# A change to a kernel

A Trainium2 kernel in raw Bass. Each change is traced through the code before it is run; then its result is given, and at the end why.

## The inputs

From the reference program:

~~~python
kernel_name = 'mk_seq_preln_d2_jaxref_r8_c04eb5'
~~~

The reference program's inputs, by name, type and shape:

~~~text
L0_attn_hidden_states: float32 [8, 512, 128]
L0_attn_W_qkv: float32 [2048, 128]
L0_attn_conv_w: float32 [2048, 1, 4]
L0_attn_W_z: float32 [1024, 128]
L0_attn_W_b: float32 [16, 128]
L0_attn_W_a: float32 [16, 128]
L0_attn_dt_bias: float32 [16]
L0_attn_A_log: float32 [16]
L0_attn_norm_weight: float32 [64]
L0_attn_W_out: float32 [128, 1024]
L0_ffn_gate_w: float32 [15, 128]
L0_ffn_fc1_w: float32 [15, 256, 128]
L0_ffn_fc1_b: float32 [15, 256]
L0_ffn_geglu_mult: float32 [15, 128]
L0_ffn_fc2_w: float32 [15, 128, 128]
L0_ffn_fc2_b: float32 [15, 128]
L0_ffn_s_fc1_w: float32 [512, 128]
L0_ffn_s_fc1_b: float32 [512]
L0_ffn_s_geglu_mult: float32 [256]
L0_ffn_s_fc2_w: float32 [128, 256]
L0_ffn_s_fc2_b: float32 [128]
L1_attn_Wq: float32 [128, 128]
L1_attn_bq: float32 [128]
L1_attn_Wk: float32 [128, 128]
L1_attn_bk: float32 [128]
L1_attn_Wv: float32 [128, 128]
L1_attn_bv: float32 [128]
L1_attn_Wo: float32 [128, 128]
L1_attn_bo: float32 [128]
L1_ffn_router_prob: float32 [4, 256, 4]
L1_ffn_norm_w: float32 [128]
L1_ffn_norm_b: float32 [128]
L1_ffn_q_w: float32 [128, 128]
L1_ffn_q_b: float32 [128]
L1_ffn_k_w: float32 [128, 128]
L1_ffn_k_b: float32 [128]
L1_ffn_v_w: float32 [128, 128]
L1_ffn_v_b: float32 [128]
L1_ffn_o_w: float32 [128, 128]
L1_ffn_o_b: float32 [128]
~~~

## The kernel

This version passes the check below. Parts that the changes do not touch are left out, as marked.

~~~python
from contextlib import ExitStack
import numpy as np
import concourse.bass as bass
from concourse import mybir
F32 = mybir.dt.float32
BF16 = mybir.dt.bfloat16
ALU = mybir.AluOpType
ACT = mybir.ActivationFunctionType
AX = mybir.AxisListType.X
B, S, D = 8, 512, 128
C = 64
NC = S // C
# ... lines 13 to 24 left out
BASE = 8
LEVELS = [8, 16, 32]
def columns():
    widths = dict(
# ... lines 29 to 32 left out
        ident=128, mean=128, masks=128 * len(LEVELS), same8=128, blk8=8, blk16=16, diag8=64, delta8=8, identc=64, half=2, sel=32, onehot=256,
        lneps=1, lneps2=1, rmseps=1, pads=5)
    at, n = {}, 0
    for name, w in widths.items():
        at[name] = (n, w)
        n += w
    return at, n
def build(nc, x_in, pack, out):
    at, npack = columns()
    with ExitStack() as ctx:
        def sb(name, shape, dt=F32):
            return ctx.enter_context(nc.sbuf_tensor(name, shape, dt))
        class Signal:
            def __init__(self, name, per, credit=0):
                self.sem, self.per, self.credit = ctx.enter_context(nc.semaphore(name)), per, credit
            def at(self, i, k):
                return i * self.per + (k + self.credit)
        W = sb("W", [128, npack])
        def w(name, lo=0, hi=None, p0=0, p1=128):
            o, n = at[name]
            return W[p0:p1, o + lo:o + (n if hi is None else hi)]
# ... lines 54 to 87 left out
        Bn = sb("arenaB", [128, 35 * 512])
# ... lines 89 to 92 left out
        Kbd, Qbd, Ktok = ([take(1).rearrange("a (p t) -> a p t", p=4) for _ in range(2)] for _ in range(3))
# ... lines 94 to 98 left out
        d1, EGc, R, Y, Yd, Ot, hq, St, Lc = (take(1) for _ in range(9))
# ... lines 100 to 102 left out
        An = sb("An", [128, 8, BASE, BASE + 1])
        X8 = sb("X8", [128, 8, BASE + 1])
        Xd = sb("Xd", [128, 8, BASE])
        prod = sb("prod", [128, 8, BASE])
# ... lines 107 to 114 left out
        ybuf = [k.rearrange("a p t -> a (p t)") for k in Kbd + Qbd]
# ... lines 116 to 144 left out
        ps = [ctx.enter_context(nc.psum_tensor(f"bank{i}", [128, 512], F32)) for i in range(8)]
# ... lines 146 to 150 left out
        part_d = nc.dram_tensor("parts_scratch", [6, 128, S], BF16, kind="Internal").ap()
# ... lines 152 to 166 left out
        tc_mm, tc_ok = Signal("tokcols_mm", 1), Signal("tokcols_ready", 1)
        s0, bd0 = Signal("state_zero", 1), Signal("blocks_zeroed", 2)
        c_cp = Signal("chunk_copied", 7)
        eg_cp = Signal("chunk_decays_copied", 1)
        c_d1 = Signal("chunk_beta_diag", 1)
        kq_mm, kt_mm, vt_mm, z_mm = (Signal(n, 1, 1) for n in ("kq_mm", "ktok_mm", "vtok_mm", "z_mm"))
        e_ok = Signal("decay_ready", 1, 1)
        lc_ok, p_dve = Signal("l_compact", 1), Signal("p_ready", 2)
        lt_ok = Signal("lt_ready", 2)
        m8_ok = Signal("l_blocks", 3)
        a8_mm, a8_ev = Signal("l_blocks_spread", 1), Signal("l_blocks_ready", 1)
        x8_ok, z8_ok = Signal("substitution", 2 * (BASE - 1)), Signal("z8_ready", 1)
        kv_ev = Signal("ktok_vtok_ready", 2)
# ... lines 180 to 186 stand in the diff
        o_mm, o_dve = Signal("o_mm", 2), Signal("o_dve", 4, 4)
        s_mm, s_dve = Signal("state_mm", 1), Signal("state_dve", 2, 2)
        hq_ok, var_ok = Signal("h_squared", NC), Signal("var_ready", NC)
        n_sd, n_rs = Signal("rms_sqrt", 1), Signal("rms_recip", 1)
        hn_ok, ot_mm, ot_ev = Signal("h_normed", NC), Signal("o_turned", NC), Signal("o_turned_ready", NC)
        op_mm = Signal("out_proj", 1)
        xr = Signal("x_updated", 3)
        gt_mm, gt_act, gt_dve = Signal("gate_mm", 1), Signal("gate_exp", 1), Signal("gate_dve", 18)
        ct_mm = Signal("comb_turned", 1)
        cb_dma, cb_in = Signal("comb_stored", 16), [Signal(f"comb_in{k}", 16) for k in range(3)]
        f1_mm, f_act, f_dve = (Signal(n, NE) for n in ("fc1_mm", "gelu_ready", "hidden_ready"))
        f_pool = Signal("weighted", E)
        f2_mm = Signal("fc2_mm", NE)
        a_mm, a_dve, a_act = Signal("attn_proj_mm", 3), Signal("attn_split", 12), Signal("attn_v", 1)
        a_wr, b_wr = ([Signal(f"{l}_part{i}_stored", 16) for i in range(6)] for l in "ab")
# ... lines 202 to 219 left out
        def hold(eng):
            eng.sem_inc(passed.sem, 1)
        def spread(eng, b, t, split, wrote, sent, dst, width):
# ... lines 223 to 226 left out
            for part in range(3):
                eng.wait_ge(wrote[3 * t + part].sem, wrote[3 * t + part].at(b, 16))
                src = part_d[3 * t + part, :, :].rearrange("(g x) t -> x g t", x=width)
                for i in range(6):
                    if order[i] == part:
                        eng.dma_start(dst[width * i:width * i + width, :, :], src).then_inc(sent.sem, 16)
        @block.sync
        def _(sp):
# ... lines 235 to 252 left out
            def sequence(b, follow):
# ... lines 254 to 256 left out
                else:
                    sp.wait_ge(xr.sem, xr.at(b, 1))
                    sp.sem_inc(x_in_s.sem, 16)
# ... lines 260 to 283 left out
            sp.sem_inc(y_out.sem, y_out.credit)
# ... lines 285 to 291 left out
        def _(pe):
# ... lines 293 to 300 left out
            def spread_scale(b, i):
                pe.wait_ge(ln_dve.sem, ln_dve.at(b, 3 * i + 2))
                for k in range(2 if i == NLN - 1 else 1):
                    for t in range(4):
                        mm = pe.matmul(ps[LN_BANK[i] + 1 - k][:, 128 * t:128 * t + 128],
                                       sd[:, k, t:t + 1].broadcast_to([128, 128]), w("ident"), start=True, stop=True)
                mm.then_inc(ln_pe.sem, 1)
            def layer_norm(b, i):
                mean(b, i)
                variance(b, i)
                spread_scale(b, i)
            def gates_in(b):
                pe.wait_ge(ln_dve.sem, ln_dve.at(b, 3))
                pe.matmul(ps[6][0:48, :], w("wab"), xn[:, :], start=True, stop=True).then_inc(ab_mm.sem, 1)
            def qkv(b, t):
                if t >= 4:
                    pe.wait_ge(taps.sem, taps.at(b, 6 * ((t - 4) // 2) + 5 + t % 2))
                pe.matmul(ps[t % 4][:, :], w("wqkv", 128 * t, 128 * t + 128), xn[:, :],
                          start=True, stop=True).then_inc(qkv_mm.sem, 1)
            pe.wait_ge(pack_in.sem, 32)
            pe.wait_ge(setup.sem, SETUP)
            for sig in (qs_mm, kq_mm, kt_mm, vt_mm, z_mm, x_mm):
                pe.sem_inc(sig.sem, sig.credit)
            pe.sem_inc(a_r.sem, 4)
            pe.sem_inc(a_s.sem, 8)
            pe.wait_ge(x_in_s.sem, x_in_s.at(0, 16))
            layer_norm(0, 0)
            gates_in(0)
            for t in range(4):
                qkv(0, t)
            with pe.Fori(0, B) as b:
                for t in range(4, NT):
                    qkv(b, t)
                    if t == 8:
                        pe.wait_ge(g_dve.sem, g_dve.at(b, 17))
                        for c in range(NC):
                            for e in range(2):
                                mm = pe.matmul(ps[7][64 * e:64 * e + 64, 16 * c:16 * c + 16],
                                               RT[:, C * c:C * c + C], w("sel", 16 * e, 16 * e + 16),
# ... lines 340 to 368 stand in the diff
                        if q % 4 == 3:
                            mm.then_inc(t8_mm.sem, 1)
                    pe.wait_ge(lt_ok.sem, lt_ok.at(n, 2))
                    for k, s in enumerate(LEVELS):
                        for h in range(2):
                            pe.wait_ge(t_ev.sem, t_ev.at(n, 2 * k + h + 1))
# ... lines 375 to 384 stand in the diff
                                pe.wait_ge(z_ev.sem, z_ev.at(n, 2 * k + h - 1))
                            if s < LEVELS[-1]:
                                for q in range(4 * h, 4 * h + 4):
                                    pe.matmul(pair(6, q), Z[:, q, :], Wm[:, q, :], start=True, stop=True)
                            for q in range(4 * h, 4 * h + 4):
                                mm = pe.matmul(pair(0, q), Wm[:, q, :], Z[:, q, :], start=True, stop=True)
                            mm.then_inc(tz_mm.sem, 1)
                def state_in(n, par):
                    pe.wait_ge(s_dve.sem, s_dve.at(n - 1, 2))
                    pe.wait_ge(s0.sem, s0.at(b, 1))
                    for p in range(4):
                        mm = pe.matmul(ps[2][:, 128 * p:128 * p + 128], Kbd[par][:, p, :],
                                       St[:, 128 * p:128 * p + 128], start=True, stop=True)
                    mm.then_inc(ks_mm.sem, 1)
                    pe.wait_ge(sz_ok.sem, sz_ok.at(n, 1))
                    for p in range(4):
                        mm = pe.matmul(ps[3][:, 128 * p:128 * p + 128], Qbd[par][:, p, :],
                                       St[:, 128 * p:128 * p + 128], start=True, stop=True)
                    mm.then_inc(qs_mm.sem, 1)
                def solve(n):
                    pe.wait_ge(r_dve.sem, r_dve.at(n, 2))
                    pe.wait_ge(z_ev.sem, z_ev.at(n, 6))
                    for q in range(8):
                        mm = pe.matmul(pair(4, q), Z[:, q, :], R[:, 128 * (q // 2):128 * (q // 2) + 128],
# ... lines 409 to 415 stand in the diff
                                       start=True, stop=True)
                        if q % 4 == 3:
                            mm.then_inc(o_mm.sem, 1)
                    pe.wait_ge(yd_ok.sem, yd_ok.at(n, 1))
                    for p in range(4):
# ... lines 421 to 448 stand in the diff
                        pe.wait_ge(ot_ev.sem, ot_ev.at(b, c - 1))
                    for p in range(4):
                        mm = pe.transpose(ps[2 + c % 2][:, 128 * p:128 * p + 128], Hall[:, c, 128 * p:128 * p + 128],
                                          w("ident"))
                    mm.then_inc(ot_mm.sem, 1)
                pe.wait_ge(ot_ev.sem, ot_ev.at(b, NC))
                for k in range(8):
                    mm = pe.matmul(ps[4][:, :], w("wout", 128 * k, 128 * k + 128), oT[:, k, :],
                                   start=(k == 0), stop=(k == 7))
                mm.then_inc(op_mm.sem, 1)
                pe.wait_ge(xr.sem, xr.at(b, 1))
                layer_norm(b, 1)
# ... lines 461 to 490 left out
                for t in range(4):
                    mm = pe.transpose(ps[6][0:E, 128 * t:128 * t + 128], lg[:, t, 0:E], w("ident"))
# ... lines 493 to 562 left out
                pe.transpose(ps[7][0:32, 0:128], mq[:, :], w("ident")).then_inc(b_tr.sem, 1)
# ... lines 564 to 599 left out
        def _(sc):
# ... lines 601 to 621 left out
            def gate_decay(b):
                sc.wait_ge(g_dve.sem, g_dve.at(b, 12))
                sc.activation(EG[0:16, :], tna[0:16, :], ACT.Exp, scale=-1.0).then_inc(g_act.sem, 1)
            def first_tap(b, t):
                sc.wait_ge(qkv_mm.sem, qkv_mm.at(b, t + 1))
                if t >= 4:
                    sc.wait_ge(conv.sem, conv.at(b, t - 3))
                sc.activation(ybuf[t % 4], ps[t % 4][:, :], ACT.Identity,
                              scale=w("convw", KSZ * t + 3, KSZ * t + 4)).then_inc(tap0.sem, 1)
            sc.wait_ge(pack_in.sem, 32)
            sc.wait_ge(setup.sem, SETUP - 1)
            sc.activation(expA[:, :], expA[:, :], ACT.Exp).then_inc(setup.sem, 1)
# ... lines 634 to 639 stand in the diff
            gate_log(0)
            gate_decay(0)
            first_tap(0, 0)
            first_tap(0, 1)
            with sc.Fori(0, B) as b:
                for t in range(0, NT, 2):
                    for t1 in (t, t + 1):
                        if t + 2 < NT:
                            first_tap(b, t1 + 2)
                    for t1 in (t, t + 1):
                        sc.wait_ge(taps.sem, taps.at(b, 3 * t + 5 + t1 % 2))
                        dst = QT[:, t1, :] if t < 4 else KT[:, t1 - 4, :] if t < 8 else VT[:, t1 - 8, :]
# ... lines 652 to 658 stand in the diff
                    sc.wait_ge(vt_mm.sem, vt_mm.at(n, 1))
                    sc.activation(Vtok[par], ps[1][:, :], ACT.Copy).then_inc(kv_ev.sem, 1)
# ... lines 661 to 667 stand in the diff
                        src = ps[4 + h][:, :].rearrange("a (p r q) -> a p r q", p=2, r=2)
                        for r in range(2):
                            ev = sc.activation(
                                Y[:, 256 * h:256 * h + 256].rearrange("a (p r v) -> a p r v", p=2, r=2)[:, :, r, :],
# ... lines 672 to 683 stand in the diff
                                sc.activation(T[:, 4 * h:4 * h + 4, :].rearrange("a q t -> a (q t)"),
# ... lines 685 to 705 stand in the diff
                    if c >= 2:
                        sc.wait_ge(var_ok.sem, var_ok.at(b, c - 1))
                    sc.activation((hq, Ot2)[c % 2], Hall[:, c, :], ACT.Square).then_inc(hq_ok.sem, 1)
                sc.wait_ge(var_ok.sem, var_ok.at(b, NC))
                sc.activation(rstd[:, :, :], var[:, :, :], ACT.Sqrt, bias=w("rmseps"), scale=1.0 / 64).then_inc(n_sd.sem, 1)
                for c in range(NC):
                    sc.wait_ge(ot_mm.sem, ot_mm.at(b, c + 1))
                    sc.activation(oT[:, :, C * c:C * c + C],
                                  ps[2 + c % 2][:, :].rearrange("a (k t) -> a k t", k=8), ACT.Copy).then_inc(ot_ev.sem, 1)
                layer_norm(b, 1)
                sc.wait_ge(gt_dve.sem, gt_dve.at(b, 3))
                sc.activation(lg[:, :, 0:E], lg[:, :, 0:E], ACT.Exp).then_inc(gt_act.sem, 1)
# ... lines 718 to 739 left out
                sc.activation(mrow[:, :], ps[7][0:32, 0:128], ACT.Copy, scale=-1.0).then_inc(b_row.sem, 1)
# ... lines 741 to 759 left out
        def _(ve):
# ... lines 761 to 786 left out
            ve.tensor_copy(An[:, :, :, 0], w("delta8").unsqueeze(1).broadcast_to([128, 8, BASE])).then_inc(setup.sem, 1)
            ve.wait_ge(setup.sem, SETUP)
            ve.sem_inc(e_ok.sem, 1)
            ve.sem_inc(o_dve.sem, 4)
            ve.sem_inc(s_dve.sem, 2)
            ve.sem_inc(fin.sem, 3)
# ... lines 793 to 849 left out
            with ve.Fori(0, B) as b:
                for t in range(2, NT, 2):
                    conv_pair(b, t)
                ve.wait_ge(tc_mm.sem, tc_mm.at(b, 1))
                ve.tensor_copy(tc[:, :, :, :].rearrange("a c q n -> a (c q n)"), ps[7][:, 0:NC * 16]).then_inc(tc_ok.sem, 1)
                ve.wait_ge(eg_dma.sem, eg_dma.at(b, 48))
                ve.wait_ge(gl_dma.sem, gl_dma.at(b, 48))
                ve.memset(St, 0.0).then_inc(s0.sem, 1)
                def v3(t):
                    return t.rearrange("a (q v) -> a q v", q=8)
                def gamma(c):
                    return tc[:, bass.ds(c, 1), 0, :].rearrange("a c q -> a (c q)").unsqueeze(2).broadcast_to([128, 8, 64])
                def decays(n, par):
                    ve.wait_ge(c_d1.sem, c_d1.at(n, 1))
                    ve.tensor_tensor_scan(Ec[par], EGc, d1, 0.0, ALU.mult, ALU.add).then_inc(e_ok.sem, 1)
# ... lines 865 to 871 stand in the diff
                def blocks(n):
                    ve.wait_ge(lc_ok.sem, lc_ok.at(n, 1))
                    ve.tensor_tensor(M8.rearrange("a (q i k) -> a q k i", q=8, i=BASE),
                                     Lc.rearrange("a (q k i) -> a q k i", q=8, i=BASE),
                                     w("blk8").unsqueeze(1).unsqueeze(3).broadcast_to([128, 8, 8, BASE]),
                                     ALU.mult).then_inc(m8_ok.sem, 1)
                    ve.wait_ge(m8_ok.sem, m8_ok.at(n, 1))
                    ve.tensor_reduce(Xd[:, :, :].rearrange("a q i -> a (q i)"), M8.rearrange("a (q k) -> a q k", k=8), AX,
                                     ALU.add).then_inc(m8_ok.sem, 1)
                    ve.wait_ge(m8_ok.sem, m8_ok.at(n, 2))
                    ve.tensor_tensor(rhs8.rearrange("a (q i j) -> a q i j", q=8, i=BASE),
                                     Xd[:, :, :].unsqueeze(3).broadcast_to([128, 8, BASE, BASE]),
                                     w("diag8").rearrange("a (i j) -> a i j", i=BASE).unsqueeze(1).broadcast_to(
                                         [128, 8, BASE, BASE]), ALU.mult).then_inc(m8_ok.sem, 1)
                def substitute(n):
                    ve.wait_ge(a8_ev.sem, a8_ev.at(n, 1))
                    for i in range(1, BASE):
                        if i > 1:
                            ve.wait_ge(x8_ok.sem, x8_ok.at(n, 2 * i - 2))
                        ve.tensor_tensor(prod[:, :, 0:i + 1], An[:, :, i, 0:i + 1], X8[:, :, 0:i + 1],
                                         ALU.mult).then_inc(x8_ok.sem, 1)
                        ve.wait_ge(x8_ok.sem, x8_ok.at(n, 2 * i - 1))
                        ve.tensor_reduce(X8[:, :, i + 1], prod[:, :, 0:i + 1], AX, ALU.add).then_inc(x8_ok.sem, 1)
                    ve.wait_ge(x8_ok.sem, x8_ok.at(n, 2 * (BASE - 1)))
                    ve.tensor_tensor(Z[:, :, :].rearrange("a q (k i) -> a q k i", i=BASE),
                                     X8[:, :, 1:BASE + 1].unsqueeze(2).broadcast_to([128, 8, 16, BASE]),
                                     w("blk16").unsqueeze(1).unsqueeze(3).broadcast_to([128, 8, 16, BASE]),
                                     ALU.mult).then_inc(z8_ok.sem, 1)
                def within(n, par):
# ... lines 901 to 907 stand in the diff
                            Ec[par][rows, :].rearrange("a (p r t) -> a p r t", p=4, r=2), ALU.mult).then_inc(p_dve.sem, 1)
                def level(n, k):
                    mask = w("masks", 128 * k, 128 * k + 128).unsqueeze(1).broadcast_to([128, 4, 128])
                    for h in range(2):
                        ve.wait_ge(x_mm.sem, x_mm.at(n, 2 * k + h + 1))
                        ve.tensor_tensor(Wm[:, 4 * h:4 * h + 4, :], ps[4 + h][:, :].rearrange("a (q t) -> a q t", q=4),
                                         mask, ALU.mult).then_inc(w_ev.sem, 1)
                def residual(n, c, par):
                    ve.wait_ge(ks_mm.sem, ks_mm.at(n, 1))
                    ve.tensor_tensor(v3(R), v3(ps[2][:, :]), gamma(c), ALU.mult).then_inc(r_dve.sem, 1)
                    ve.wait_ge(r_dve.sem, r_dve.at(n, 1))
                    ve.wait_ge(kv_ev.sem, kv_ev.at(n, 2))
                    ve.tensor_tensor(R, Vtok[par], R, ALU.subtract).then_inc(r_dve.sem, 1)
                def outer(n, c):
                    ve.wait_ge(qs_mm.sem, qs_mm.at(n, 1))
                    ve.tensor_tensor(v3(Ot), v3(ps[3][:, :]), gamma(c), ALU.mult).then_inc(o_dve.sem, 1)
                def last_decay(n, par):
                    ve.wait_ge(y_ev.sem, y_ev.at(n, 2))
                    ve.tensor_tensor(v3(Yd), v3(Y), v3(Ec[par])[:, :, 63:64].broadcast_to([128, 8, 64]),
                                     ALU.mult).then_inc(yd_ok.sem, 1)
                def new_state(n, c):
                    glast = glB[:, :, bass.ds(c, 1)].broadcast_to([128, 8, 64])
                    ve.tensor_tensor(v3(St), v3(St), glast, ALU.mult).then_inc(s_dve.sem, 1)
# ... lines 931 to 937 stand in the diff
                            ov = Ot[:, 256 * h:256 * h + 256].rearrange("a (p r v) -> a p r v", p=2, r=2)[:, :, r, :]
                            src = ps[6 + h][:, :].rearrange("a (p r q) -> a p r q", p=2, r=2)[:, :, r, 64 * r:64 * r + 64]
# ... lines 940 to 979 stand in the diff
                                     ALU.add).then_inc(var_ok.sem, 1)
                ve.wait_ge(n_sd.sem, n_sd.at(b, 1))
                ve.reciprocal(rstd[:, :, :], rstd[:, :, :]).then_inc(n_rs.sem, 1)
                ve.wait_ge(n_rs.sem, n_rs.at(b, 1))
                for c in range(NC):
                    hv = Hall[:, c, :].rearrange("a (q v) -> a q v", q=8)
                    ve.tensor_tensor(hv, hv, rstd[:, c, :].unsqueeze(2).broadcast_to([128, 8, 64]),
                                     ALU.mult).then_inc(hn_ok.sem, 1)
                ve.wait_ge(op_mm.sem, op_mm.at(b, 1))
                ve.wait_ge(y_out.sem, y_out.at(b - 1, 16))
                ve.tensor_tensor(x[:, :], x0[:, :], ps[4][:, :], ALU.add).then_inc(xr.sem, 1)
                layer_norm(b, 1)
# ... lines 992 to 1007 left out
                hold(ve)
# ... lines 1009 to 1017 left out
                hold(ve)
# ... lines 1019 to 1054 left out
                def split(sig, k0, src, parts):
                    ve.tensor_copy(parts[0], src).then_inc(sig.sem, 1)
                    ve.wait_ge(sig.sem, sig.at(b, k0 + 1))
                    ve.tensor_tensor(r1, src, parts[0], ALU.subtract).then_inc(sig.sem, 1)
                    ve.wait_ge(sig.sem, sig.at(b, k0 + 2))
                    ve.tensor_copy(parts[1], r1).then_inc(sig.sem, 1)
                    ve.wait_ge(sig.sem, sig.at(b, k0 + 3))
                    ve.tensor_tensor(r1, r1, parts[1], ALU.subtract).then_inc(sig.sem, 1)
                    ve.wait_ge(sig.sem, sig.at(b, k0 + 4))
                    ve.tensor_copy(parts[2], r1).then_inc(sig.sem, 1)
                    ve.wait_ge(sig.sem, sig.at(b, k0 + 5))
                def project(sig_mm, sig, bank, bias, k0, dst, parts, scale):
                    ve.tensor_scalar(dst, ps[bank][:, :], bias, scale, ALU.add, ALU.mult).then_inc(sig.sem, 1)
                    ve.wait_ge(sig.sem, sig.at(b, k0 + 1))
                    split(sig, k0 + 1, dst, parts)
# ... lines 1070 to 1073 left out
                hold(ve)
# ... lines 1075 to 1147 left out
        def _(po):
            po.wait_ge(pack_in.sem, 32)
            with po.Fori(0, B) as b:
                po.wait_ge(fin.sem, fin.at(b - 1, 3))
                hold(po)
                po.memset(P[0], 0.0).then_inc(bd0.sem, 1)
                po.memset(P[1], 0.0).then_inc(bd0.sem, 1)
                half = w("half").unsqueeze(1).unsqueeze(3)
                def copies(n, c, par):
                    tok = bass.ds(c * C, C)
                    po.wait_ge(eg_dma.sem, eg_dma.at(b, 48))
                    po.wait_ge(tc_ok.sem, tc_ok.at(b, 1))
                    po.wait_ge(e_ok.sem, e_ok.at(n - 1, 1))
                    hold(po)
                    po.tensor_copy(EGc.rearrange("a (q t) -> a q t", q=8), egB[:, :, tok]).then_inc(eg_cp.sem, 1)
                    po.tensor_tensor(d1.rearrange("a (q t) -> a q t", q=8),
                                     w("identc").unsqueeze(1).broadcast_to([128, 8, C]),
                                     tc[:, bass.ds(c, 1), 1, :].rearrange("a c q -> a (c q)").unsqueeze(2).broadcast_to([128, 8, C]),
                                     ALU.mult).then_inc(c_d1.sem, 1)
# ... lines 1167 to 1174 stand in the diff
                                         src[:, :, tok].unsqueeze(2).broadcast_to([128, 4, 2, C]),
# ... lines 1176 to 1181 stand in the diff
                def triangle(n):
                    po.wait_ge(lc_ok.sem, lc_ok.at(n, 1))
                    po.wait_ge(x_mm.sem, x_mm.at(n - 1, 6))
                    hold(po)
                    po.tensor_tensor(LT[:, :, :].rearrange("a q (e t) -> a q e t", e=2),
                                     Lc.rearrange("a (q t) -> a q t", q=8).unsqueeze(2).broadcast_to([128, 8, 2, C]),
                                     half.broadcast_to([128, 8, 2, C]), ALU.mult).then_inc(lt_ok.sem, 1)
                    po.wait_ge(lt_ok.sem, lt_ok.at(n, 1))
                    hold(po)
                    po.affine_select(out=LT, in_=LT, compare_op=ALU.not_equal, fill=1.0, base=0,
# ... lines 1192 to 1203 stand in the diff
                    po.wait_ge(f_dve.sem, f_dve.at(b, j + 1))
                    third = cb_in[(j - 2) // 5]
                    po.wait_ge(third.sem, third.at(b, 16))
                    if j >= 5:
                        po.wait_ge(f2_mm.sem, f2_mm.at(b, j - 2))
                    po.tensor_tensor(act[j % 3], hid[j % 3], combB[:, j - 2, :], ALU.mult).then_inc(f_pool.sem, 1)
                po.wait_ge(f2_mm.sem, f2_mm.at(b, NE))
                hold(po)
                po.memset(zero[:, 0:16], 0.0).then_inc(zero_ok.sem, 1)
                po.wait_ge(zero_ok.sem, zero_ok.at(b, 1))
                hold(po)
                with po.Fori(0, H1 // 2) as e2:
                    n = b * (H1 // 2) + e2
                    for i in range(2):
                        po.wait_ge(a_dma.sem, a_dma.at(b, 12 * 16))
                        po.wait_ge(a_s.sem, a_s.at(n, 4 * i - 4))
                        hold(po)
# ... lines 1221 to 1225 left out
                hold(po)
                po.memset(Vflat, 0.0).then_inc(b_pool.sem, 1)
                po.wait_ge(b_pool.sem, b_pool.at(b, 1))
                hold(po)
# ... lines 1230 to 1233 left out
                hold(po)
                po.memset(KH[96:97, :, :], 1.0).then_inc(b_pool.sem, 1)
                po.wait_ge(b_pool.sem, b_pool.at(b, 3))
                hold(po)
def _head_order():
    return [(2 * p + e) * 2 + r for e in range(2) for p in range(4) for r in range(2)]
def pack_inputs(i):
# ... lines 1241 to 1275 left out
    parts["ident"], parts["mean"] = eye, np.full((128, 128), 1.0 / 128, f)
# ... lines 1277 to 1280 left out
    parts["masks"] = np.concatenate([doubling(s) for s in LEVELS], 1)
    parts["same8"] = (r // BASE == c // BASE).astype(f)
    parts["blk8"] = (r % C // BASE == np.arange(8)[None, :]).astype(f)
    parts["blk16"] = (r // BASE == np.arange(16)[None, :]).astype(f)
    parts["diag8"] = -(r % BASE == np.tile(np.arange(BASE), BASE)[None, :]).astype(f)
    parts["delta8"] = (r % BASE == np.arange(BASE)[None, :]).astype(f)
# ... lines 1287 to 1298 left out
    at, n = columns()
# ... lines 1300 to 1315 left out
~~~

## The check

Each version is built for the chip and then run in the instruction-level simulator with its race detector on. The run must end, and the outputs must be finite and agree with the reference within bounds. A version can fail by a data race, a semaphore race, a deadlock, NaN or inf, wrong values, a read of memory that it has not written, or a refusal by the build. The simulator fills memory that was never written with NaN and refuses most reads of bytes that still belong to an earlier tile.

## Change 1, to the kernel above

~~~diff
--- before.py
+++ after.py
@@ -180,7 +180,7 @@
         sz_ok = Signal("silu_z_ready", 1)
         t8_mm = Signal("t8_mm", 2)
         x_mm, w_ev = Signal("level_x_mm", 6, 6), Signal("level_w_ready", 6)
-        tz_mm, t_ev, z_ev = Signal("level_tz_mm", 6), Signal("level_t_ready", 6), Signal("level_z_ready", 6, 6)
+        tz_mm, t_ev, z_ev = Signal("level_tz_mm", 6), Signal("level_t_ready", 6, 6), Signal("level_z_ready", 6, 6)
         ks_mm, qs_mm = Signal("ks_mm", 1), Signal("qs_mm", 1, 2)
         r_dve = Signal("r_dve", 2)
         y_mm, y_ev, yd_ok = Signal("y_mm", 2), Signal("y_ready", 2), Signal("yd_ready", 1)
@@ -340,29 +340,31 @@
                                                start=True, stop=True)
                         mm.then_inc(tc_mm.sem, 1)
                 def front_kq(n, par):
-                    pe.wait_ge(c_cp.sem, c_cp.at(n, 7))
-                    pe.wait_ge(z_ev.sem, z_ev.at(n - 1, 6))
+                    pe.wait_ge(c_cp.sem, c_cp.at(n, 4))
+                    pe.wait_ge(t_ev.sem, t_ev.at(n - 1, 6))
                     for p in range(4):
-                        mm = pe.matmul(ps[0][:, 128 * p:128 * p + 128], Kbd[par][:, p, :],
+                        mm = pe.matmul(ps[6][:, 128 * p:128 * p + 128], Kbd[par][:, p, :],
                                        KQc[:, p, :, :], start=True, stop=True)
                     mm.then_inc(kq_mm.sem, 1)
                     for p in range(4):
-                        mm = pe.transpose(ps[1][:, 128 * p:128 * p + 128], Kbd[par][:, p, :], w("ident"))
+                        mm = pe.transpose(ps[7][:, 128 * p:128 * p + 128], Kbd[par][:, p, :], w("ident"))
                     mm.then_inc(kt_mm.sem, 1)
                 def front_zv(n):
+                    pe.wait_ge(c_cp.sem, c_cp.at(n, 7))
                     pe.wait_ge(o_dve.sem, o_dve.at(n - 1, 1))
                     for e in range(2):
                         mm = pe.matmul(ps[3][64 * e:64 * e + 64, :], xch[:, :], w("wz", 512 * e, 512 * e + 512),
                                        start=True, stop=True)
                     mm.then_inc(z_mm.sem, 1)
-                    pe.wait_ge(kv_ev.sem, kv_ev.at(n, 1))
+                    pe.wait_ge(z_ev.sem, z_ev.at(n - 1, 6))
                     for p in range(4):
                         mm = pe.transpose(ps[1][:, 128 * p:128 * p + 128], Vc[:, 2 * p:2 * p + 2, :], w("ident"))
                     mm.then_inc(vt_mm.sem, 1)
                 def spread_blocks(n):
                     pe.wait_ge(m8_ok.sem, m8_ok.at(n, 3))
-                    pe.matmul(ps[4][:, :], w("same8"), rhs8, start=True, stop=True).then_inc(a8_mm.sem, 1)
-                def inverse(n):
+                    pe.wait_ge(z_ev.sem, z_ev.at(n - 1, 5))
+                    pe.matmul(ps[0][:, :], w("same8"), rhs8, start=True, stop=True).then_inc(a8_mm.sem, 1)
+                def inverse(n, par=None):
                     pe.wait_ge(z8_ok.sem, z8_ok.at(n, 1))
                     for q in range(8):
                         mm = pe.transpose(pair(4, q), Z[:, q, :], w("ident"))
@@ -375,10 +377,11 @@
                             for q in range(4 * h, 4 * h + 4):
                                 mm = pe.matmul(pair(4, q), LT[:, q, :], T[:, q, :], start=True, stop=True)
                             mm.then_inc(x_mm.sem, 1)
+                        if s == LEVELS[-1] and par is not None:
+                            front_kq(n + 1, par)
                         for h in range(2):
                             pe.wait_ge(w_ev.sem, w_ev.at(n, 2 * k + h + 1))
                             if k == 0:
-                                pe.wait_ge(p_dve.sem, p_dve.at(n, 2))
                                 pe.wait_ge(kv_ev.sem, kv_ev.at(n, 2))
                                 pe.wait_ge(o_dve.sem, o_dve.at(n - 1, 3))
                             else:
@@ -409,7 +412,10 @@
                                        start=True, stop=True)
                         if q % 4 == 3:
                             mm.then_inc(y_mm.sem, 1)
-                def outputs(n, par):
+                def outputs(n, par, more=True):
+                    if more:
+                        pe.wait_ge(p_dve.sem, p_dve.at(n + 1, 2))
+                        pe.wait_ge(kv_ev.sem, kv_ev.at(n + 1, 1))
                     pe.wait_ge(y_ev.sem, y_ev.at(n, 2))
                     for q in range(8):
                         mm = pe.matmul(pair(6, q), P[par][:, q, :], Y[:, 128 * (q // 2):128 * (q // 2) + 128],
@@ -421,28 +427,26 @@
                         mm = pe.matmul(ps[2][:, 128 * p:128 * p + 128], Ktok[par][:, p, :],
                                        Yd[:, 128 * p:128 * p + 128], start=True, stop=True)
                     mm.then_inc(s_mm.sem, 1)
-                def step(n, par):
+                def step(n, par, more=True):
                     state_in(n, par)
-                    front_kq(n + 1, 1 - par)
+                    spread_blocks(n + 1)
                     solve(n)
                     front_zv(n + 1)
-                    pe.wait_ge(y_ev.sem, y_ev.at(n, 2))
-                    spread_blocks(n + 1)
                     outputs(n, par)
-                    inverse(n + 1)
+                    inverse(n + 1, par if more else None)
                 n0 = b * NC
+                pe.wait_ge(tc_ok.sem, tc_ok.at(b, 1))
                 front_kq(n0, 0)
                 front_zv(n0)
-                pe.wait_ge(tc_ok.sem, tc_ok.at(b, 1))
                 spread_blocks(n0)
-                inverse(n0)
+                inverse(n0, 1)
                 with pe.Fori(0, NC // 2 - 1) as c2:
                     for par in range(2):
                         step(n0 + c2 * 2 + par, par)
-                step(n0 + (NC - 2), 0)
+                step(n0 + (NC - 2), 0, more=False)
                 state_in(n0 + (NC - 1), 1)
                 solve(n0 + (NC - 1))
-                outputs(n0 + (NC - 1), 1)
+                outputs(n0 + (NC - 1), 1, more=False)
                 for c in range(NC):
                     pe.wait_ge(hn_ok.sem, hn_ok.at(b, c + 1))
                     if c >= 2:
@@ -634,6 +638,7 @@
             sc.wait_ge(setup.sem, SETUP)
             sc.sem_inc(a_e.sem, 4)
             sc.sem_inc(z_ev.sem, 6)
+            sc.sem_inc(t_ev.sem, 6)
             layer_norm(0, 0)
             gate_beta(0)
             gate_exp(0)
@@ -652,7 +657,7 @@
                         sc.activation(dst, ybuf[t1 % 4], ACT.Silu).then_inc(conv.sem, 1)
                 def k_out(n, par):
                     sc.wait_ge(kt_mm.sem, kt_mm.at(n, 1))
-                    sc.activation(Ktok[par].rearrange("a p t -> a (p t)"), ps[1][:, :], ACT.Copy).then_inc(kv_ev.sem, 1)
+                    sc.activation(Ktok[par].rearrange("a p t -> a (p t)"), ps[7][:, :], ACT.Copy).then_inc(kv_ev.sem, 1)
                 def zv_out(n, par):
                     sc.wait_ge(z_mm.sem, z_mm.at(n, 1))
                     sc.activation(sz[par], ps[3][:, :], ACT.Silu).then_inc(sz_ok.sem, 1)
@@ -661,7 +666,7 @@
                 def blocks_out(n):
                     sc.wait_ge(a8_mm.sem, a8_mm.at(n, 1))
                     sc.activation(An[:, :, :, 1:BASE + 1].rearrange("a q i j -> a (q i) j"),
-                                  ps[4][:, :].rearrange("a (q j) -> a q j", j=BASE), ACT.Copy).then_inc(a8_ev.sem, 1)
+                                  ps[0][:, :].rearrange("a (q j) -> a q j", j=BASE), ACT.Copy).then_inc(a8_ev.sem, 1)
                 def y_outs(n):
                     for h in range(2):
                         sc.wait_ge(y_mm.sem, y_mm.at(n, h + 1))
@@ -672,12 +677,14 @@
                                 src[:, :, r, 64 * r:64 * r + 64], ACT.Copy)
                             if r == 1:
                                 ev.then_inc(y_ev.sem, 1)
-                def inverse(n):
+                def inverse(n, par=None):
                     for h in range(2):
                         sc.wait_ge(t8_mm.sem, t8_mm.at(n, h + 1))
                         sc.activation(T[:, 4 * h:4 * h + 4, :].rearrange("a q t -> a (q t)"), ps[4 + h][:, :],
                                       ACT.Copy).then_inc(t_ev.sem, 1)
                     for k, s in enumerate(LEVELS):
+                        if s == LEVELS[-1] and par is not None:
+                            k_out(n + 1, par)
                         for h in range(2):
                             sc.wait_ge(tz_mm.sem, tz_mm.at(n, 2 * k + h + 1))
                             if s < LEVELS[-1]:
@@ -685,21 +692,20 @@
                                               ps[6 + h][:, :], ACT.Copy).then_inc(t_ev.sem, 1)
                             sc.activation(Z[:, 4 * h:4 * h + 4, :].rearrange("a q t -> a (q t)"),
                                           ps[h][:, :], ACT.Copy).then_inc(z_ev.sem, 1)
-                def step(n, par):
-                    k_out(n + 1, 1 - par)
+                def step(n, par, more=True):
+                    blocks_out(n + 1)
                     y_outs(n)
                     zv_out(n + 1, 1 - par)
-                    blocks_out(n + 1)
-                    inverse(n + 1)
+                    inverse(n + 1, par if more else None)
                 n0 = b * NC
                 k_out(n0, 0)
                 zv_out(n0, 0)
                 blocks_out(n0)
-                inverse(n0)
+                inverse(n0, 1)
                 with sc.Fori(0, NC // 2 - 1) as c2:
                     for par in range(2):
                         step(n0 + c2 * 2 + par, par)
-                step(n0 + (NC - 2), 0)
+                step(n0 + (NC - 2), 0, more=False)
                 y_outs(n0 + (NC - 1))
                 for c in range(NC):
                     sc.wait_ge(o_dve.sem, o_dve.at(b * NC + c, 4))
@@ -865,7 +871,7 @@
                 def triangle(n, par):
                     ve.wait_ge(e_ok.sem, e_ok.at(n, 1))
                     ve.wait_ge(kq_mm.sem, kq_mm.at(n, 1))
-                    kk = ps[0][:, :].rearrange("a (p q t) -> a p q t", p=4, q=2)[:, :, 0, :]
+                    kk = ps[6][:, :].rearrange("a (p q t) -> a p q t", p=4, q=2)[:, :, 0, :]
                     ve.tensor_tensor(Lc.rearrange("a (p r t) -> a p r t", p=4, r=2),
                                      kk.unsqueeze(2).broadcast_to([128, 4, 2, 64]),
                                      Ec[par].rearrange("a (p r t) -> a p r t", p=4, r=2), ALU.mult).then_inc(lc_ok.sem, 1)
@@ -901,7 +907,7 @@
                     ve.wait_ge(bd0.sem, bd0.at(b, 2))
                     for e in range(2):
                         rows = slice(64 * e, 64 * e + 64)
-                        src = ps[0][rows, :].rearrange("a (p q t) -> a p q t", p=4, q=2)[:, :, 1, :]
+                        src = ps[6][rows, :].rearrange("a (p q t) -> a p q t", p=4, q=2)[:, :, 1, :]
                         ve.tensor_tensor(
                             P[par][rows, :, 64 * e:64 * e + 64].rearrange("a (p r) t -> a p r t", r=2),
                             src.unsqueeze(2).broadcast_to([64, 4, 2, 64]),
@@ -931,7 +937,7 @@
                     ve.wait_ge(s_mm.sem, s_mm.at(n, 1))
                     ve.wait_ge(s_dve.sem, s_dve.at(n, 1))
                     ve.tensor_tensor(St, St, ps[2][:, :], ALU.add).then_inc(s_dve.sem, 1)
-                def heads(n, c, par):
+                def heads(n):
                     for h in range(2):
                         ve.wait_ge(o_mm.sem, o_mm.at(n, h + 1))
                         for r in range(2):
@@ -940,40 +946,49 @@
                             ins = ve.tensor_tensor(ov, ov, src, ALU.add)
                             if r == 1:
                                 ins.then_inc(o_dve.sem, 1)
+                def gated(n, c, par):
                     ve.wait_ge(o_dve.sem, o_dve.at(n, 3))
                     hc = Hall[:, bass.ds(c, 1), :].rearrange("a c n -> a (c n)")
                     ve.scalar_tensor_tensor(hc, Ot, 0.125, sz[par], ALU.mult, ALU.mult).then_inc(o_dve.sem, 1)
-                def step(n, c, par):
+                def step(n, c, par, more=True):
                     residual(n, c, par)
-                    decays(n + 1, 1 - par)
-                    triangle(n + 1, 1 - par)
                     outer(n, c)
-                    blocks(n + 1)
+                    within(n + 1, 1 - par)
+                    substitute(n + 1)
                     last_decay(n, par)
-                    substitute(n + 1)
-                    within(n + 1, 1 - par)
+                    heads(n)
                     new_state(n, c)
                     level(n + 1, 0)
-                    heads(n, c, par)
+                    gated(n, c, par)
                     level(n + 1, 1)
+                    if more:
+                        decays(n + 2, par)
                     level(n + 1, 2)
+                    if more:
+                        triangle(n + 2, par)
+                        blocks(n + 2)
                 n0 = b * NC
                 decays(n0, 0)
                 triangle(n0, 0)
                 blocks(n0)
+                within(n0, 0)
                 substitute(n0)
-                within(n0, 0)
-                for k in range(len(LEVELS)):
-                    level(n0, k)
+                level(n0, 0)
+                level(n0, 1)
+                decays(n0 + 1, 1)
+                level(n0, 2)
+                triangle(n0 + 1, 1)
+                blocks(n0 + 1)
                 with ve.Fori(0, NC // 2 - 1) as c2:
                     for par in range(2):
                         step(n0 + c2 * 2 + par, c2 * 2 + par, par)
-                step(n0 + (NC - 2), NC - 2, 0)
+                step(n0 + (NC - 2), NC - 2, 0, more=False)
                 residual(n0 + (NC - 1), NC - 1, 1)
                 outer(n0 + (NC - 1), NC - 1)
                 last_decay(n0 + (NC - 1), 1)
+                heads(n0 + (NC - 1))
                 new_state(n0 + (NC - 1), NC - 1)
-                heads(n0 + (NC - 1), NC - 1, 1)
+                gated(n0 + (NC - 1), NC - 1, 1)
                 for c in range(NC):
                     ve.wait_ge(hq_ok.sem, hq_ok.at(b, c + 1))
                     ve.tensor_reduce(var[:, c, :], (hq, Ot2)[c % 2].rearrange("a (q v) -> a q v", q=8), AX,
@@ -1167,8 +1182,6 @@
                     po.wait_ge(conv.sem, conv.at(b, NT))
                     po.wait_ge(qs_mm.sem, qs_mm.at(n - 2, 1))
                     po.wait_ge(kq_mm.sem, kq_mm.at(n - 1, 1))
-                    po.wait_ge(z_mm.sem, z_mm.at(n - 1, 1))
-                    po.wait_ge(vt_mm.sem, vt_mm.at(n - 1, 1))
                     hold(po)
                     for dst, src in ((Kbd[par], KT), (Qbd[par], QT)):
                         po.tensor_tensor(dst.rearrange("a p (e t) -> a p e t", e=2),
@@ -1176,6 +1189,9 @@
                                          half.broadcast_to([128, 4, 2, C]), ALU.mult).then_inc(c_cp.sem, 1)
                     po.tensor_copy(KQc[:, :, 0, :], KT[:, :, tok]).then_inc(c_cp.sem, 1)
                     po.tensor_copy(KQc[:, :, 1, :], QT[:, :, tok]).then_inc(c_cp.sem, 1)
+                    po.wait_ge(z_mm.sem, z_mm.at(n - 1, 1))
+                    po.wait_ge(vt_mm.sem, vt_mm.at(n - 1, 1))
+                    hold(po)
                     for h in range(2):
                         po.tensor_copy(Vc[:, 4 * h:4 * h + 4, :], VT[:, 4 * h:4 * h + 4, tok]).then_inc(c_cp.sem, 1)
                     po.tensor_copy(xch[:, :], xn[:, tok]).then_inc(c_cp.sem, 1)
@@ -1192,12 +1208,12 @@
                                      pattern=[[0, 8], [-1, 128]], channel_multiplier=1).then_inc(lt_ok.sem, 1)
                 n0 = b * NC
                 copies(n0, 0, 0)
+                triangle(n0)
+                copies(n0 + 1, 1, 1)
                 with po.Fori(0, NC // 2 - 1) as c2:
                     for par in range(2):
-                        triangle(n0 + c2 * 2 + par)
-                        copies(n0 + c2 * 2 + par + 1, c2 * 2 + par + 1, 1 - par)
-                triangle(n0 + (NC - 2))
-                copies(n0 + (NC - 1), NC - 1, 1)
+                        triangle(n0 + c2 * 2 + (par + 1))
+                        copies(n0 + c2 * 2 + (par + 2), c2 * 2 + (par + 2), par)
                 triangle(n0 + (NC - 1))
                 po.wait_ge(gt_dve.sem, gt_dve.at(b, 18))
                 for j in range(2, NE):
~~~

### Trace

1. Hunks in order.
- `t_ev` gains credit 6; scalar adds `sem_inc(t_ev.sem, 6)`.
- PE `front_kq`: banks 0/1 become 6/7, with waits `c_cp` 4 and `t_ev.at(n-1, 6)`.
- `front_zv`: takes the `c_cp` 7 wait; its bank 1 guard becomes `z_ev.at(n-1, 6)`.
- `spread_blocks`: bank 4 becomes 0, guarded by `z_ev.at(n-1, 5)`.
- `inverse`: calls `front_kq(n+1)` at level 32; loses the `p_dve` wait.
- `outputs`: waits `p_dve` and `kv_ev` of n+1.
- PE `step`: `spread_blocks(n+1)` moves before `solve(n)`; its `y_ev` wait goes.
- Scalar: reads banks 7 and 0; `k_out` moves into `inverse`.
- Vector: bank 6 for `kk` and `src`; `heads` is split from `gated`; `within` and `substitute` of n+1 move before `last_decay(n)`; `decays`, `triangle` and `blocks` run a chunk earlier.
- Pool: the `z_mm`/`vt_mm` waits move after the KQc copies; the loop shifts by one.

2. Semaphore `t_ev`. Per chunk: 2 from T8, 2 at level 8, 2 at level 16, so 6. `front_kq(0)` waits `at(-1, 6)` = -6+12 = 6, met by the credit. Inside `inverse(0, 1)`, `front_kq(1)` waits `at(0, 6)` = 12, which is the credit plus chunk 0's six, all issued by scalar before level 32. Other uses go through `at`, so the numbers agree.

3. Banks 6/7. `front_kq(n+2)` overwrites T products of n+1 only after all six evacuations. The outputs held there earlier were read by `heads(n)`, and `inverse(n+1)` waits `o_dve.at(n, 3)` before level 8 writes the banks. `outputs(n)` overwrites kq/ktok of n+1 after `p_dve.at(n+1, 2)` and `kv_ev.at(n+1, 1)`. The earlier `triangle(n+1)` read on vector precedes `within(n+1)`. At a batch start, bank 7 was read by the `tc` copy, covered by the moved `tc_ok` wait. The readers of bank 6's gate output are in left-out lines; `g_dve.at(b, 17)` is waited for beforehand, but the rest cannot be traced.

4. Banks 0/1. `spread_blocks(n+1)` needs level 32 of chunk n evacuated from bank 0: the fifth `z_ev`. `inverse(n+1)` writes bank 0 after `z8_ok`, which follows `a8_ev`. Bank 1 gets V after `z_ev.at(n, 6)`, and level 8 waits `kv_ev` 2 before rewriting it. Banks 4/5 for T8 follow `y_ev.at(n, 2)` in `outputs(n)`. The bank moves hold.

5. Do the pipelines deadlock? For chunk 2, `front_kq(2)` in `inverse(1)` waits `c_cp.at(2, 4)`. Pool reaches `copies(2)` after `triangle(1)`, which needs `lc_ok(1)` (vector prologue) and `x_mm.at(0, 6)` (PE, `inverse(0)`). `copies(2)` then needs `e_ok(1)`, `qs_mm(0)` and `kq_mm(1)`, all issued earlier. Its V part needs `z_mm(1)` and `vt_mm(1)`, from step 0's `front_zv(1)`. Vector's `decays(2)` needs `c_d1(2)`, issued before those waits. Last trip i=5: Pool runs `triangle(6)`, `copies(7, 7, 1)`, then `triangle(7)`. The last PE step passes `par=None`, so nothing asks for chunk 8, and `outputs(6)` waits for `within(7)`, which vector does issue. No cycle appears.

6. Pool buffers. KQc is rewritten after `kq_mm.at(n-1, 1)`; Kbd/Qbd[par] after `qs_mm.at(n-2, 1)`; Vc and xch after the moved waits. LT is rewritten after `x_mm.at(n-1, 6)`. Lc of n+1 is overwritten by vector `triangle(n+2)` after `kq_mm(n+2)`, which PE issues after `lt_ok(n+1, 2)`. These are ordered. Whether M8 or rhs8 aliases another arena buffer stands in left-out lines.

7. Moving `substitute(n+1)` ahead of `last_decay(n)`: who still reads Z? `substitute` ends with `ve.tensor_tensor(Z[:, :, :]...).then_inc(z8_ok.sem, 1)`. PE's `solve(n)` reads the same single buffer: `pe.matmul(pair(4, q), Z[:, q, :], R[...])`, q from 0 to 7.

Before the change, vector ran `last_decay(n)` first, and its `ve.wait_ge(y_ev.sem, y_ev.at(n, 2))` implied both solve halves complete. PE also waited `y_ev.at(n, 2)` before spreading the blocks.

8. New order with n=0. PE: `state_in(0)` (increments `ks_mm`, `qs_mm`), `spread_blocks(1)` (increments `a8_mm`), `solve(0)`. Vector: `residual(0)` waits `ks_mm(0)` and `kv_ev`, then gives `r_dve` 2; `outer(0)` waits `qs_mm(0)`; `within(1)` waits `bd0`; `substitute(1)` waits `a8_ev(1)`. The remaining waits in `substitute` are on `x8_ok`, vector's own count.
`a8_ev(1)` comes from `blocks_out(1)`, which waits only `a8_mm(1)`, and scalar's step now starts with it, before `y_outs(0)`. Every signal vector sees before the Z write was issued by PE before `solve(0)`.

9. Could another edge close it? `solve` waits `r_dve.at(n, 2)` and `z_ev.at(n, 6)`; those order earlier writes before the solve, not the solve before the next write. Its only signal is `y_mm`, consumed by `y_outs` to give `y_ev`, and vector's first wait on that is in `last_decay(n)`, now after `substitute(n+1)`. `front_zv` gives nothing vector awaits in between. Nothing orders the eight matmul reads before the Z overwrite. The Trainium skill's architecture page says engines run in parallel and synchronise only through semaphores. The fourteen small vector operations before the write probably let the solve finish in time, but that is timing, not an ordering. It recurs in every step, n=0 to 6 of each batch.

10. Remaining place: the tail. `heads(n0+7)` now precedes `new_state`. It reads Ot, written by `outer(n0+7)`, after a wait on `o_mm.at(n, 1)`. In normal steps `front_zv(n+1)` waits `o_dve.at(n, 1)` before `outputs(n)`, so the write is covered. The tail has no `front_zv`, and the `yd_ok` wait on PE comes after `o_mm`. So no semaphore covers this vector read-after-write; only `last_decay` stands between. The VectorE page measured that one intervening operation removes the stale read, so this is a lesser suspicion that a detector might or might not flag.

11. Weighing. Bank moves, credits and wait order hold, so a hang or wrong values is unlikely. The unordered write of Z by `substitute(n+1)` against `solve(n)`'s reads lacks any edge on every schedule and occurs first in step 0. The Ot read in the tail comes later and is weaker. The forecast is a data race on Z.

Verdict before the run: it fails with a data race (chance of passing: 4 in 100).

### Result

The version failed with a data race.

~~~text
RaceCondition: Single-core race (core 0)
WRITE(arenaB) without proper synchronization with prior op READ(arenaB) which is PE instruction #147, but this WRITE is only synchronized with PE instructions through #146.
Prior Instruction I-576 :  PE Matmult wait:S[level_z_ready]>=R[PE_tmp_573] out=[dt.float32@bank4_set:[[512, 128], [1, 128]]] in=[dt.float32@arenaB_set+11264:[[17920, 128], [1, 128]], dt.float32@arenaB_set+15872:[[17920, 128], [1, 128]]] start_tensor_calc=True stop_tensor_calc=True tile_size=(128, 128) tile_position=(0, 0) 
Current Instruction I-3435 : DVE TensorTensor wait:S[substitution]>=R[DVE_tmp_3432] out=[dt.float32@arenaB_set+15872:[[17920, 128], [1, 1024]]] in=[dt.float32@X8_set+1:[[72, 128], [9, 8], [0, 16], [1, 8]], dt.float32@W_set+12871:[[13321, 128], [0, 8], [1, 16], [0, 8]]] op=AluOpType.mult  update:S[z8_ready]++1
~~~

## Trying a fix

Steps 7 to 9 found it: PE I-576 (PE #147) is a `solve` matmul reading Z at arenaB+15872; DVE I-3435 is `substitute`'s Z write, synchronised only through #146. The write needs `y_mm`'s second count. Step 10's tail `heads` likewise needs a wait for `outer`'s Ot.

~~~diff
--- before.py
+++ after.py
@@ -890,5 +890,5 @@
                                      w("diag8").rearrange("a (i j) -> a i j", i=BASE).unsqueeze(1).broadcast_to(
                                          [128, 8, BASE, BASE]), ALU.mult).then_inc(m8_ok.sem, 1)
-                def substitute(n):
+                def substitute(n, solving=True):
                     ve.wait_ge(a8_ev.sem, a8_ev.at(n, 1))
                     for i in range(1, BASE):
@@ -900,4 +900,6 @@
                         ve.tensor_reduce(X8[:, :, i + 1], prod[:, :, 0:i + 1], AX, ALU.add).then_inc(x8_ok.sem, 1)
                     ve.wait_ge(x8_ok.sem, x8_ok.at(n, 2 * (BASE - 1)))
+                    if solving:
+                        ve.wait_ge(y_mm.sem, y_mm.at(n - 1, 2))
                     ve.tensor_tensor(Z[:, :, :].rearrange("a q (k i) -> a q k i", i=BASE),
                                      X8[:, :, 1:BASE + 1].unsqueeze(2).broadcast_to([128, 8, 16, BASE]),
@@ -939,4 +941,5 @@
                     ve.tensor_tensor(St, St, ps[2][:, :], ALU.add).then_inc(s_dve.sem, 1)
                 def heads(n):
+                    ve.wait_ge(o_dve.sem, o_dve.at(n, 1))
                     for h in range(2):
                         ve.wait_ge(o_mm.sem, o_mm.at(n, h + 1))
@@ -973,5 +976,5 @@
                 blocks(n0)
                 within(n0, 0)
-                substitute(n0)
+                substitute(n0, solving=False)
                 level(n0, 0)
                 level(n0, 1)
~~~

`y_mm.at(n - 1, 2)` is raised by the last matmul reading the old Z; that solve itself waits only for `residual` and earlier evacuations, and PE's waits ahead of it in `state_in` and `spread_blocks` are met by work that vector and scalar issue in an earlier step or the prologue, so no cycle forms. The prologue follows the previous tail's `y_ev` wait. `heads` waits on an increment vector has already issued, adding no counts. The remaining risk is a hidden fault: `blocks` now runs beside level 32, and the arena places of M8 and rhs8 are left out. A pass is likelier than not. Chance of passing: 77 in 100.

The patched version passed the check.

The run confirms that the ordered Z write passes and that the added waits do not deadlock; it was not run on a chip. The patch cures the fault: the `y_mm` wait stands after the fourteen small operations, so only the Z write loses its overlap with `solve`. The `heads` wait mends the tail but was not tested alone, so its need is not proven. The forecast named its guess about M8 and rhs8 as resting on left-out lines.

## Why change 1 failed

The deciding rule is the one on the Trainium skill's architecture page: engines run in parallel and synchronise only through semaphores. In the passing kernel, `last_decay(n)` came before `substitute(n + 1)` and waited `y_ev.at(n, 2)`, and PE waited for it too before `spread_blocks(n + 1)`. The hazard exists on a chip as well.

The trace in hindsight. Steps 7 to 9 decided it: Z named as the shared buffer, `a8_ev` as vector's last edge, `y_ev` as the lost guard. The recount agrees: `t_ev` 6 and 12, fourteen operations, steps n=0 to 6.

The first result settles the race on Z. It does not by itself settle the freedom from deadlock in step 5, but the patched version keeps the same schedule and passes, which supports that and the bank moves.

Step 10's second suspicion, `heads` reading Ot in the tail with no wait, is covered in the patched version by `o_dve.at(n, 1)`; whether the checker flags it alone was not tried. Step 3's gate readers and step 6's aliasing rested on left-out lines. "probably let the solve finish in time" in step 9 was a guess about timing.

To carry over. When a software pipeline moves the next chunk's write to a single buffer ahead of a wait on this chunk's result, list that buffer's readers on other engines and find, for each of them, a wait ahead of the write that its last read's completion satisfies, directly or through a chain of other engines' waits.
